# A change to a kernel

A Trainium2 kernel in raw Bass. Each change is traced through the code before it is run; then its result is given, and at the end why.

## The inputs

From the reference program:

~~~python
kernel_name = 'mk_adaln_d1_jaxref_r4_3edea1'
~~~

The reference program's inputs, by name, type and shape:

~~~text
L0_attn_x: float32 [8, 1024, 256]
L0_attn_Wq: float32 [256, 256]
L0_attn_bq: float32 [256]
L0_attn_Wk: float32 [256, 256]
L0_attn_bk: float32 [256]
L0_attn_Wv: float32 [256, 256]
L0_attn_bv: float32 [256]
L0_attn_Wp: float32 [256, 256]
L0_attn_bp: float32 [256]
L0_ffn_wqkv: float32 [2, 256, 1536]
L0_ffn_q_scale: float32 [2, 64]
L0_ffn_k_scale: float32 [2, 64]
L0_ffn_wo: float32 [2, 512, 256]
L0_ffn_ln_g: float32 [2, 256]
L0_ffn_ln_b: float32 [2, 256]
L0_ffn_w1: float32 [2, 256, 1364]
L0_ffn_b1: float32 [2, 1364]
L0_ffn_w2: float32 [2, 682, 256]
L0_ffn_b2: float32 [2, 256]
L0_c: float32 [8, 256]
L0_wmod: float32 [256, 1536]
~~~

## The kernel

This version passes the check below. Parts that the changes do not touch are left out, as marked.

~~~python
from contextlib import ExitStack
import numpy as np
import concourse.bass as bass
from concourse import mybir
F32 = mybir.dt.float32
F32R = mybir.dt.float32r
BF16 = mybir.dt.bfloat16
I32 = mybir.dt.int32
ALU = mybir.AluOpType
ACT = mybir.ActivationFunctionType
AX = mybir.AxisListType
P = 128
B, T, C = 8, 1024, 256
# ... lines 14 to 16 left out
LN_EPS = 1e-5
# ... lines 18 to 44 left out
    def __init__(self, sems, nc, name, per, by=1):
        self.sem, self.per, self.by, self.seen = sems.enter_context(nc.semaphore(name)), per, by, 0
        sems.signals.append(self)
    def at(self, i, n):
        return i * (self.per * self.by) + ((self.per + n) * self.by + 1)
    def before(self, i, n):
        return self.at(i, n - self.per)
class Chain(Signal):
    def start(self, eng, i):
        self.eng, self.i, self.seen = eng, i, 0
    def step(self, ins):
        self.seen += 1
        ins.then_inc(self.sem, 1)
        self.eng.wait_ge(self.sem, self.at(self.i, self.seen))
    def end(self):
        assert self.seen == self.per, (self.seen, self.per)
# ... lines 61 to 64 left out
def newton_rsqrt(eng, chain, y, v, tmp):
    chain.step(eng.tensor_tensor(tmp, y, y, ALU.mult))
    chain.step(eng.scalar_tensor_tensor(out=tmp, in0=tmp, scalar=-0.5, in1=v, op0=ALU.mult, op1=ALU.mult))
    return eng.scalar_tensor_tensor(out=y, in0=tmp, scalar=1.5, in1=y, op0=ALU.add, op1=ALU.mult)
def modulation_stage(nc, sems, c_in, wmod, mod_dram):
    with ExitStack() as ctx:
        sb = lambda name, shape, dt=F32: ctx.enter_context(nc.sbuf_tensor(name, shape, dt))
# ... lines 72 to 169 left out
    start, rate, _ = PASS1_AT[g]
# ... lines 171 to 173 left out
def attention_stage(nc, sems, x_in, w_in, b_in, mod_dram, x1_dram, f_dram, parts_dram, max_dram, turns):
    with ExitStack() as ctx:
        sb = lambda name, shape, dt=F32: ctx.enter_context(nc.sbuf_tensor(name, shape, dt))
        ps = lambda name, shape, dt=F32: ctx.enter_context(nc.psum_tensor(name, shape, dt))
        sig = lambda name, per, by=1: Signal(sems, nc, name, per, by)
        plain = lambda name: sems.enter_context(nc.semaphore(name))
# ... lines 180 to 195 left out
        aggr = sb("a_aggr", [P, TB, 2])
        rstd = sb("a_rstd", [P, TB])
        var = sb("a_var", [P, TB])
        var_tmp = sb("a_var_tmp", [P, TB])
        h_hi = sb("a_h_hi", [P, CK, T], F32R)
        h_lo = sb("a_h_lo", [P, CK, T], F32R)
        qk = sb("a_qk", [P, 2 * CK, T])
# ... lines 203 to 217 left out
        ring = [ps(f"a_ring{n}", [P, 1024]) for n in range(2)]
# ... lines 219 to 221 left out
        NR, NU, NPREP = len(RING_FILLS), LAST * NUNIT, len(PREP_FILLS)
        NT = len(TERMS_Q)
        w_loaded = plain("a_w_loaded")
        const_made = plain("a_const_made")
        hi_split = plain("a_w_hi_split")
# ... lines 227 to 266 left out
        NORM_STEPS, MAXIMA_STEPS = 14, 5
        lead_steps = Chain(sems, nc, "a_lead_steps", NORM_STEPS + MAXIMA_STEPS)
        dve_steps = Chain(sems, nc, "a_dve_steps", 2 * NORM_STEPS + G1 * MAXIMA_STEPS + 2 * G1)
        pool_steps = Chain(sems, nc, "a_pool_steps", 2)
# ... lines 271 to 673 left out
                def take_values(p):
                    slot, full, read, k = ring_slot(("v", p))
                    dve.wait_ge(full.sem, full.at(ahead, k + 1))
                    for t in range(4):
                        ins = dve.tensor_tensor(v_t[:, 4 * p + t, :, 0:D1],
                                                slot[:, t * C:(t + 1) * C].rearrange("p (h d) -> p h d", d=D1),
                                                b_v[:, :].rearrange("p (h d) -> p h d", d=D1), ALU.add)
                    ins.then_inc(read.sem, 1)
# ... lines 682 to 796 left out
H2, D2, WIN = 8, 64, 128
NWIN = T // WIN
PAIRS = H2 // 2
NPP = NWIN * PAIRS
INNER = H2 * D2
HID = C * 4 * 2 // 3
HK = -(-HID // P)
HPAD = HK * P
HLAST = HID - (HK - 1) * P
QK_SCALE = 8.0
NORM_MIN = 1e-12
UNIT = 2
UT = UNIT * WIN
NU = NWIN // UNIT
# ... lines 811 to 815 left out
K_RING = 3
# ... lines 817 to 820 left out
def key_slots(w):
    slots = [u % K_RING for _, u in key_blocks(w)]
# ... lines 823 to 828 stand in the diff
    freqs = np.arange(T, dtype=f)[:, None] * (f(1.0) / f(10000.0) ** (half / f(D2)))[None, :]
    base = (half + f(0.4 * D2)) / f(1.4 * D2)
    scale = base[None, :] ** ((np.arange(T, dtype=f) - f(T // 2)) / f(WIN // 2))[:, None]
    two = lambda a, b: np.concatenate([a, b], axis=1).astype(f)
    cos, sin, scale = two(np.cos(freqs), np.cos(freqs)), two(-np.sin(freqs), np.sin(freqs)), two(scale, scale)
    return np.stack([cos * scale, sin * scale, cos / scale, sin / scale]).astype(f)
def plan_mlp():
    plan = {}
    put = lambda step, *piece: plan.setdefault(step, []).append(piece)
    for u, s in ((-1, FIRST), (0, 13), (1, 21), (2, 29)):
        put(s, "moments", u, None)
        put(s + 1, "norm", u, None)
        put(s + 2, "hT", u, None)
# ... lines 842 to 872 stand in the diff
            slots["ot"].append(("oT", (pp - MEET_LAG) // PAIRS))
        if 0 <= pp - OUT_LAG < NPP and (pp - OUT_LAG) % PAIRS == PAIRS - 1:
            slots["t"].append(("wo", (pp - OUT_LAG) // PAIRS))
    return slots
FILLS = plan_fills()
FILL_AT = {f: (name, n, sum(1 for x in fills[:n] if x[0] != "oT"))
           for name, fills in FILLS.items() for n, f in enumerate(fills)}
def layer_stage(nc, sems, pre, f_in, f_out, tables, wqkv, qs, ks, wo, lg, lb, w1, b1, w2, b2, mod_dram, x1_dram, turns,
                final):
    with ExitStack() as ctx:
        sb = lambda name, shape, dt=F32: ctx.enter_context(nc.sbuf_tensor(f"{pre}_{name}", shape, dt))
        ps = lambda name, shape, dt=F32: ctx.enter_context(nc.psum_tensor(f"{pre}_{name}", shape, dt))
        sig = lambda name, per, by=1: Signal(sems, nc, f"{pre}_{name}", per, by)
        plain = lambda name: sems.enter_context(nc.semaphore(f"{pre}_{name}"))
# ... lines 887 to 891 left out
        tab = sb("tab", [P, 2, 2, NWIN, D2])
        qk_scale = sb("qk_scale", [P, 2, D2])
        ln_g = sb("ln_g", [P, CK])
# ... lines 895 to 902 left out
# ... lines 903 to 911 stand in the diff
        var_log = sb("var_log", [P, UNIT])
        inv = sb("inv", [P, NWIN, 2 * H2])
        inv_tmp = sb("inv_tmp", [P, 2 * H2])
        scale_q = sb("scale_q", [P, NWIN, H2])
# ... lines 916 to 924 left out
        stats = sb("stats", [P, UNIT, 2, 6])
        aggr = sb("aggr", [P, UNIT, 2])
# ... lines 927 to 932 stand in the diff
        ag = sb("ag", [P, HK, 2, UT])
        hid_p = part("hid", [P, HK, UT])
        flat = lambda x, names: x.rearrange(f"p {names} -> p ({names})")
# ... lines 936 to 938 left out
        read = {n: sig(f"read_{n}", len(fills)) for n, fills in FILLS.items()}
        const_made = plain("const_made")
        stage_zero = plain("stage_zero")
        raw_loaded = [plain(f"raw_loaded{n}") for n in range(7)]
        hi_split = plain("hi_split")
# ... lines 944 to 947 left out
# ... lines 948 to 960 stand in the diff
# ... lines 961 to 964 left out
        pairs_met = sig("pairs_met", NPP)
# ... lines 966 to 974 left out
        hid_lo = sig("hid_lo", 2 * NU)
        b2_added = sig("b2_added", NU)
# ... lines 977 to 983 stand in the diff
# ... lines 984 to 992 left out
        sample_before = lambda i, closing: turns - 1 if closing or turns == 1 else (i + (turns - 1)) % turns
        blocks_of = lambda u: slice(UNIT * (u % NU), UNIT * (u % NU) + UNIT)
# ... lines 995 to 1001 stand in the diff
        pieces += [(w1_raw[n], w1_p[0][:, n, :, :], w1_p[1][:, n, :, :]) for n in range(CK)]
# ... lines 1003 to 1005 left out
# ... lines 1006 to 1012 stand in the diff
# ... lines 1013 to 1036 left out
                                 .rearrange("(p m) -> p m", m=1)).then_inc(small_loaded, 16)
            sp.dma_start(b2_r[:, 0, :], b2.partition_broadcast(P)).then_inc(small_loaded, 16)
            def body(i, closing=False):
                before = sample_before(i, closing)
                if final:
                    sp.wait_ge(finished.sem, finished.before(i, NU))
                    sp.dma_start(x1_l[:, :, :], rows_of(x1_dram, before, -1)).then_inc(x1_loaded.sem, 16)
                for pp in range(FIRST, STEPS):
# ... lines 1045 to 1055 left out
                              .then_inc(f_loaded[u // 2].sem, 16)
                    for piece, u, m in pieces_at(pp, closing):
                        if piece != "w2":
                            continue
                        name, n, _ = FILL_AT[(piece, u, m)]
                        if final:
                            sp.wait_ge(finished.sem, finished.at(i, u + 2))
                        else:
                            sp.wait_ge(read[name].sem, read[name].at(i, n + 1))
                        sp.dma_start(rows_of(f_out, before if u < 0 else i, u), fr[:, blocks_of(u), :])\
                          .then_inc(f_stored[u % NU].sem, 16)
# ... lines 1067 to 1078 left out
        def _(pool):
            for raw in w1_raw:
                pool.memset(raw[:, :, HID:HPAD], 0.0).then_inc(stage_zero, 1)
            pool.memset(fr[:, TB - UNIT:TB, :], 0.0).then_inc(stage_zero, 1)
            pool.memset(hs[:, :, :], 0.0).then_inc(stage_zero, 1)
            pool.memset(b1_c[:, :, :], 0.0).then_inc(stage_zero, 1)
            pool.memset(ident[:, :], 0.0).then_inc(const_made, 1)
            pool.memset(mask[:, :, :], 0.0).then_inc(const_made, 1)
            for t in turned:
# ... lines 1088 to 1094 stand in the diff
            pool.affine_select(out=m[:, 0:4:3, :], in_=m[:, 0:4:3, :], compare_op=ALU.is_ge, fill=MASKED,
                               base=0, pattern=[[0, 2], [1, WIN]], channel_multiplier=-1).then_inc(const_made, 1)
            pool.affine_select(out=m[:, 1:3, :], in_=m[:, 1:3, :], compare_op=ALU.is_ge,
                               fill=MASKED, base=0, pattern=[[0, 2], [-1, WIN]], channel_multiplier=1)\
                .then_inc(const_made, 1)
# ... lines 1100 to 1106 left out
            pool.wait_ge(lo_split, TAIL_PIECE + 1)
# ... lines 1108 to 1121 stand in the diff
                def share_out(pp):
                    lo = WIN if pp < PAIRS else 0
                    pool.wait_ge(share_done.sem, share_done.at(i, pp + 1))
                    weights = e[:, pp % E_RING, :, lo:]
# ... lines 1126 to 1132 stand in the diff
                        pool.wait_ge(normed.sem, normed.at(i, u + 2))
# ... lines 1134 to 1136 left out
                    elif piece == "product":
                        for half in range(2):
                            ms = slice(HK // 2 * half, HK // 2 * (half + 1))
                            pool.wait_ge(hid_hi.sem, hid_hi.at(i, 2 * (u + 1) + half + 1))
                            pool.tensor_tensor(hid_p[1][:, ms, :], ag[:, ms, 0, :], hid_p[0][:, ms, :].bitcast(F32),
                                               ALU.subtract).then_inc(hid_lo.sem, 1)
                    elif piece == "w2" and final:
                        name, n, _ = FILL_AT[(piece, u, m)]
                        pool.wait_ge(read[name].sem, read[name].at(i, n + 1))
                        if u >= 0:
                            pool.wait_ge(gate_loaded.sem, gate_loaded.at(i, 1))
                        pool.wait_ge(x1_loaded.sem, x1_loaded.at(i, u + 2))
# ... lines 1149 to 1152 left out
                        pool.tensor_tensor(rows, rows, x1_l[:, :, :], ALU.add).then_inc(finished.sem, 1)
                for pp in range(FIRST, STEPS):
# ... lines 1155 to 1166 stand in the diff
            for n, (raw, hi, lo) in enumerate(pieces):
                act.wait_ge(raw_loaded[n], 16 * n_loads[n])
                act.activation(hi, raw, ACT.Copy).then_inc(hi_split, 1)
# ... lines 1170 to 1175 stand in the diff
                def wait_full(what):
# ... lines 1177 to 1193 stand in the diff
                    act.activation(q_p[0][:, w % 2, :, :].rearrange("p a t -> p (a t)"), src[:, :], ACT.Copy)\
                       .then_inc(q_hi.sem, 1)
                def take_k(w):
# ... lines 1197 to 1209 stand in the diff
                    for hh in range(2):
# ... lines 1211 to 1213 left out
                        ins = act.activation(weights, weights, ACT.Exp, scale=-1.0, bias=bias[:, pp, hh:hh + 1],
                                             accum_out=total[:, pp, hh:hh + 1])
                    ins.then_inc(exp_done.sem, 1)
                def inverse_root(done, k, seeded, out, src, log):
                    act.wait_ge(done.sem, done.at(i, k))
                    act_steps.step(act.activation(log, src, ACT.Ln))
                    act.activation(out, log, ACT.Exp, scale=-0.5).then_inc(seeded.sem, 1)
# ... lines 1221 to 1227 left out
                def piece_of_mlp(piece, u, m):
# ... lines 1229 to 1242 left out
                    elif piece == "product":
                        for half in range(2):
                            ms = slice(HK // 2 * half, HK // 2 * (half + 1))
                            act.wait_ge(multiplied.sem, multiplied.at(i, 2 * (u + 1) + half + 1))
                            act.activation(hid_p[0][:, ms, :], ag[:, ms, 0, :], ACT.Copy).then_inc(hid_hi.sem, 1)
                for pp in range(FIRST, STEPS):
                    if not closing:
                        if pp in (FIRST, F_LATER):
                            half = int(pp == F_LATER)
                            for c in range(CK):
# ... lines 1253 to 1279 stand in the diff
                    act_steps.end()
            def take_turned(eng, i, pp):
                name, n, k = FILL_AT[("et", pp)]
                eng.wait_ge(full[name].sem, full[name].at(i, k + 1))
                if pp >= 2:
                    eng.wait_ge(pairs_met.sem, pairs_met.at(i, pp - 1))
                lo = 1 if pp < PAIRS else 0
                dst = e_t[:, pp % 2, :, :].rearrange("p (h b) t -> p h b t", h=2)[:, :, lo:, :]
                src = bank[name][:, :].rearrange("p (h b t) -> p h b t", h=2, b=2)[:, :, lo:, :]
                eng.activation(dst, src, ACT.Copy).then_inc(read[name].sem, 1)
            loop(act, body)
        @block.tensor
        def _(pe):
            pe.wait_ge(const_made, n_const - 1)
            pe.wait_ge(lo_split, len(pieces))
            def body(i, closing=False):
                def fill(what):
                    name, n, _ = FILL_AT[what]
                    pe.wait_ge(read[name].sem, read[name].at(i, n))
                    return bank[name], full[name].sem
                def read_of(what):
                    name, n, _ = FILL_AT[what]
# ... lines 1302 to 1314 left out
                def project(what, w):
                    if what == "q" and w % 4 == 0:
                        read_of(("fT", w // 4, 0))
                        read_of(("fT", w // 4, 1))
                    slot, done = fill((what, w))
                    at = INNER * "qkv".index(what)
                    for c in range(CK):
                        tok = slice(w * WIN + 1 - c, (w + 1) * WIN + 1 - c)
                        mm = three(slot[:, :], lambda a: turned[a][:, c, tok], lambda b: wqkv_p[b][:, c, at:at + INNER],
                                   c == 0, c == CK - 1)
                    mm.then_inc(done, 1)
                def turn_qk(what, w):
                    a = int(what == "kT")
                    if a:
                        pe.wait_ge(rotated.sem, rotated.at(i, w + 1))
                    else:
                        pe.wait_ge(summed_parts.sem, summed_parts.at(i, 2 * w + 1))
                    slot, done = fill((what, w))
                    for p in range(PAIRS):
                        mm = pe.transpose(slot[:, p * P:(p + 1) * P],
                                          qk_rot[:, a, 2 * p:2 * p + 2, :].rearrange("p h d -> p (h d)"),
                                          ident[:, :])
                    mm.then_inc(done, 1)
# ... lines 1338 to 1406 left out
                for pp in range(FIRST, STEPS):
# ... lines 1408 to 1429 stand in the diff
                        piece_of_mlp(*x)
            loop(pe, body)
        @block.vector
        def _(dve):
            for n, (raw, hi, lo) in enumerate(pieces):
# ... lines 1435 to 1440 stand in the diff
                dve_steps.start(dve, i)
                step = dve_steps.step
                def wait_full(what):
                    name, n, k = FILL_AT[what]
# ... lines 1445 to 1480 stand in the diff
                    w, p = pp // PAIRS, pp % PAIRS
                    lo = WIN if w == 0 else 0
                    for hh in range(2):
                        name, _, _ = FILL_AT[("s", pp, hh)]
                        src, back = bank[name], read[name].sem
# ... lines 1486 to 1489 left out
                def query_lo(w):
                    src, back = wait_full(("qT", w))
                    dve.wait_ge(q_hi.sem, q_hi.at(i, w + 1))
                    hi, lo = (x[:, w % 2, :, :].rearrange("p a t -> p (a t)") for x in q_p)
                    dve.tensor_tensor(lo, src[:, :], hi.bitcast(F32), ALU.subtract).then_inc(back, 1)
                def key_lo(w):
                    src, back = wait_full(("kT", w))
                    dve.wait_ge(k_hi.sem, k_hi.at(i, w + 1))
                    hi, lo = (x[:, :, w % K_RING, :] for x in k_p)
                    dve.tensor_tensor(lo, src[:, :].rearrange("p (a t) -> p a t", a=PAIRS), hi.bitcast(F32),
                                      ALU.subtract).then_inc(back, 1)
# ... lines 1501 to 1520 left out
                    dve.tensor_tensor(o_p[1][:, :, :].rearrange("p a t -> p (a t)"), bank["ot"][:, :],
                                      o_p[0][:, :, :].rearrange("p a t -> p (a t)").bitcast(F32), ALU.subtract)\
                        .then_inc(read["ot"].sem, 1)
# ... lines 1524 to 1528 left out
                def moments(u):
# ... lines 1530 to 1533 left out
                    dve.wait_ge(shifted.sem, count(shifted, min(2 * (w + UNIT), 2 * NWIN - 1)))
                    for t in range(UNIT):
# ... lines 1536 to 1550 stand in the diff
                                                    ALU.subtract, ALU.mult)
                    ins.then_inc(normed.sem, 1)
                def piece_of_mlp(piece, u, m):
# ... lines 1554 to 1557 left out
                    elif piece == "hT":
# ... lines 1559 to 1563 left out
                        dve.sem_inc(back, 1)
                    elif piece == "ag":
                        if m == 0:
                            dve.wait_ge(hid_lo.sem, hid_lo.at(i, 2 * (u + 1)))
                        src, back = wait_full((piece, u, m))
                        dve.wait_ge(gelu_done.sem, gelu_done.at(i, HK * (u + 1) + m + 1))
                        dve.scalar_tensor_tensor(out=ag[:, m, 0, :], in0=src[:, 0:UT], scalar=b1_c[:, 0, m:m + 1],
                                                 in1=ag[:, m, 1, :], op0=ALU.add, op1=ALU.mult).then_inc(back, 1)
                        if m % (HK // 2) == HK // 2 - 1:
                            name, n, _ = FILL_AT[(piece, u, m)]
                            dve.wait_ge(read[name].sem, read[name].at(i, n + 1))
                            dve.sem_inc(multiplied.sem, 1)
                    elif piece == "w2":
                        src, back = wait_full((piece, u, m))
                        dve.wait_ge(b2_added.sem, b2_added.at(i, u + 2))
                        rows = fr[:, blocks_of(u), :].rearrange("p t c -> p (t c)")
                        dve.tensor_tensor(rows, src[:, :], rows, ALU.add).then_inc(back, 1)
                def activated(pp, lo, hi):
                    for x in pieces_at(pp, closing):
                        if x[0] == "ag" and lo <= x[2] < hi:
                            piece_of_mlp(*x)
# ... lines 1585 to 1588 left out
                for pp in range(FIRST, STEPS):
                    if not closing:
# ... lines 1591 to 1594 left out
# ... lines 1595 to 1625 stand in the diff
# ... lines 1626 to 1631 left out
DEPTH = 2
def stage(nc, program, *args):
    with ExitStack() as ctx:
        sems = Semaphores(nc, ctx)
        program(nc, sems, *args)
        clear(nc, sems.all)
def build(nc, ins, tables, out, turns=B):
# ... lines 1639 to 1650 left out
        final = layer == DEPTH - 1
# ... lines 1652 to 1658 left out
    arrays, ins = {}, {}
    for name in _INS:
        arrays[f"in_{name}"] = np.ascontiguousarray(inputs[name])
        ins[name] = nc.dram_tensor(f"in_{name}", arrays[f"in_{name}"].shape, F32, kind="ExternalInput").ap()
# ... lines 1663 to 1668 left out
~~~

## The check

Each version is built for the chip and then run in the instruction-level simulator with its race detector on. The run must end, and the outputs must be finite and agree with the reference within bounds. A version can fail by a data race, a semaphore race, a deadlock, NaN or inf, wrong values, a read of memory that it has not written, or a refusal by the build. The simulator fills memory that was never written with NaN and refuses most reads of bytes that still belong to an earlier tile.

## Change 1, to the kernel above

~~~diff
--- before.py
+++ after.py
@@ -823,6 +823,7 @@
     return slice(slots[0], slots[-1] + 1, max(slots[-1] - slots[0], 1))
 STEPS = NPP + OUT_LAG
 F_LATER = FIRST + 3
+CONSTS = (3.0, -QK_SCALE / 4, LN_EPS)
 def rotary_tables():
     f = np.float32
     half = np.arange(0, D2, 2, dtype=f)
@@ -842,31 +843,38 @@
         for m in range(HK):
             put(s + 3, "ag", u, m)
         put(s + 4, "product", u, None)
-        put(s + 5 + int(u < 0), "w2", u, None)
+        put(s + 6, "w2", u, None)
     assert max(plan) < STEPS and sum(len(x) for x in plan.values()) == NU * (5 + HK)
     return plan
 MLP_AT = plan_mlp()
+PROJECTED_AT = (("q", -6), ("k", -5), ("v", 1))
+TURNED_AT = (("qT", -3), ("kT", -2))
+def window_at(pp, step):
+    w, p = divmod(pp - step, PAIRS)
+    return w if p == 0 and 0 <= w < NWIN else None
 def plan_fills():
-    slots = {name: [] for name in ("p", "t", "s0", "s1", "et", "ot", "m0", "m1")}
-    n_m = 0
+    slots = {name: [] for name in ("t", "s0", "s1", "et", "ot", "r0", "r1", "r2")}
+    n_r = 0
+    def ring(fill):
+        nonlocal n_r
+        slots[f"r{n_r % 3}"].append(fill)
+        n_r += 1
     for pp in range(FIRST, STEPS):
         if pp in (FIRST, F_LATER):
             slots["et"].append(("fT", int(pp == F_LATER), 0))
             slots["ot"].append(("fT", int(pp == F_LATER), 1))
-        for what, step in (("q", -6), ("k", -5), ("v", 0)):
+        for what, step in PROJECTED_AT:
             if (pp - step) % PAIRS == 0 and 0 <= (pp - step) // PAIRS < NWIN:
-                slots["p"].append((what, (pp - step) // PAIRS))
-        if pp % PAIRS == PAIRS - 1 and 0 <= (pp + 1) // PAIRS < NWIN:
-            slots["t"].append(("kT", (pp + 1) // PAIRS))
-        if pp % PAIRS == 2 and 0 <= (pp + 2) // PAIRS < NWIN:
-            slots["t"].append(("qT", (pp + 2) // PAIRS))
+                ring((what, (pp - step) // PAIRS))
+        for what, step in TURNED_AT:
+            if (pp - step) % PAIRS == 0 and 0 <= (pp - step) // PAIRS < NWIN:
+                slots["t"].append((what, (pp - step) // PAIRS))
         if 0 <= pp < NPP:
             for hh in range(2):
                 slots[f"s{hh}"].append(("s", pp, hh))
         for piece, u, m in sorted(MLP_AT.get(pp, ()), key=lambda x: x[0] == "hT"):
             if piece in ("ag", "w2", "hT"):
-                slots[f"m{n_m % 2}"].append((piece, u, m))
-                n_m += 1
+                ring((piece, u, m))
         if 0 <= pp - TURN_LAG < NPP:
             slots["et"].append(("et", pp - TURN_LAG))
         if 0 <= pp - MEET_LAG < NPP and (pp - MEET_LAG) % PAIRS == 0:
@@ -903,9 +911,8 @@
         x1_l = sb("x1_l", [P, UNIT, C]) if final else None
         hs = sb("hs", [P, TB, P])
         turned = part("turned", [P, CK, T + 2])
-        qk = sb("qk", [P, 2, H2, D2])
+        sq = sb("sq", [P, 2, H2, D2])
         rot = sb("rot", [P, 2, H2, D2])
-        sq = rot[:, :, :, :].rearrange("p a h d -> p (a h) d")
         qk_rot = sb("qk_rot", [P, 2, H2, D2])
         sums = sb("sums", [P, NWIN, 2 * H2])
         logs = sb("logs", [P, 2 * H2])
@@ -927,6 +934,9 @@
         var = sb("var", [P, UNIT])
         var_tmp = sb("var_tmp", [P, UNIT])
         rstd = sb("rstd", [P, UNIT])
+        spare = sb("spare", [P, 1])
+        consts = sb("consts", [P, len(CONSTS), 2 * H2])
+        const = lambda value, n: consts[:, CONSTS.index(value), 0:n]
         hn = sb("hn", [P, UNIT, C])
         h_scaled = sb("h_scaled", [P, CK, UT])
         h_t = part("h_t", [P, CK, UT])
@@ -948,13 +958,16 @@
         gate_loaded = sig("gate_loaded", 1, 16)
         x1_loaded = sig("x1_loaded", NU, 16)
         f_hi = sig("f_hi", 4)
-        squared = sig("squared", NWIN)
+        squared = sig("squared", 2 * NWIN)
         summed = sig("summed", NWIN)
-        inv_done = sig("inv_done", NWIN)
+        sums_seen = sig("sums_seen", NWIN)
+        clipped = sig("clipped", NWIN)
         inv_seeded = sig("inv_seeded", NWIN)
+        scale_done = sig("scale_done", NWIN)
+        aggr_done = sig("aggr_done", NU)
         var_done = sig("var_done", NU)
         rstd_seeded = sig("rstd_seeded", NU)
-        turned_parts = sig("turned_parts", NWIN)
+        rstd_done = sig("rstd_done", NU)
         summed_parts = sig("summed_parts", 2 * NWIN)
         rotated = sig("rotated", NWIN)
         exp_done = sig("exp_done", NPP)
@@ -977,7 +990,8 @@
         gated = sig("gated", NU)
         finished = sig("finished", NU)
         f_stored = [sig(f"f_stored{u}", 1, 16) for u in range(NU)]
-        dve_steps = Chain(sems, nc, f"{pre}_dve_steps", 5 * NU + 4 * NWIN)
+        dve_steps = Chain(sems, nc, f"{pre}_dve_steps", NU)
+        pool_steps = Chain(sems, nc, f"{pre}_pool_steps", 3 * NU + 4 * NWIN)
         act_steps = Chain(sems, nc, f"{pre}_act_steps", NU + NWIN)
         prime(nc, sems.signals)
         block = ctx.enter_context(nc.Block())
@@ -995,7 +1009,7 @@
         rows_of = lambda dram, i, u: dram[i, UT * (u % NU):UT * (u % NU + 1), :].rearrange("(t p) c -> p t c", p=P)
         w1_raw = [x[:, 0:2 * HPAD].rearrange("p (a n) -> p a n", a=2) for x in (fr_flat, ag_flat)]
         wqkv_raw = [flat(e[:, :, :, :], "n h s")[:, 0:3 * INNER], flat(v[:, :, :, :], "w h d")]
-        wo_raw = flat(qk[:, :, :, :], "a h d").rearrange("p (k c) -> p k c", c=C)
+        wo_raw = flat(rot[:, :, :, :], "a h d").rearrange("p (k c) -> p k c", c=C)
         w2_raw = ag_flat[:, 2 * HPAD:2 * HPAD + (HK - 1) * C].rearrange("p (k c) -> p k c", c=C)
         w2_tail = flat(hs[:, 0:2, :], "t c")
         pieces = [(wqkv_raw[n], wqkv_p[0][:, n, :], wqkv_p[1][:, n, :]) for n in range(CK)]
@@ -1006,7 +1020,7 @@
         W1_PIECE, TAIL_PIECE = CK, 2 * CK
         n_loads = [2 if W1_PIECE <= n < TAIL_PIECE else 1 for n in range(len(pieces))]
         NSMALL = 4 + 2 + 2 + 4 + 1
-        n_const = 8 + int(final)
+        n_const = 8 + len(CONSTS) + int(final)
         @block.sync
         def _(sp):
             for n in range(CK):
@@ -1088,7 +1102,9 @@
                 pool.memset(t[:, :, 0:1].bitcast(F32), 0.0).then_inc(const_made, 1)
             if final:
                 pool.memset(gate_r[:, :, :], 0.0).then_inc(const_made, 1)
-            pool.wait_ge(const_made, 4 + int(final))
+            for n, value in enumerate(CONSTS):
+                pool.memset(consts[:, n, :], value).then_inc(const_made, 1)
+            pool.wait_ge(const_made, 4 + len(CONSTS) + int(final))
             pool.affine_select(out=ident[:, :], in_=ident[:, :], compare_op=ALU.not_equal, fill=1.0, base=0,
                                pattern=[[-1, P]], channel_multiplier=1).then_inc(const_made, 1)
             m = mask[:, :, :].rearrange("p a (b n) -> p (a b) n", b=2)
@@ -1108,14 +1124,31 @@
             pool.memset(hs[0:1, 0, :], 0.0).then_inc(const_made, 1)
             pool.wait_ge(const_made, n_const)
             def body(i, closing=False):
-                def rotate(w):
-                    pool.wait_ge(turned_parts.sem, turned_parts.at(i, w + 1))
-                    for a in range(2):
-                        pool.tensor_tensor(qk_rot[:, a, :, :], qk_rot[:, a, :, :], rot[:, a, :, :], ALU.add)\
-                            .then_inc(summed_parts.sem, 1)
+                pool_steps.start(pool, i)
+                step = pool_steps.step
+                def rotate(what, w):
+                    name, n, _ = FILL_AT[(what, w)]
+                    pool.wait_ge(read[name].sem, read[name].at(i, n + 1))
+                    a = int(what == "k")
+                    pool.tensor_tensor(qk_rot[:, a, :, :], qk_rot[:, a, :, :], rot[:, a, :, :], ALU.add)\
+                        .then_inc(summed_parts.sem, 1)
+                def clip_sums(w):
+                    pool.wait_ge(summed.sem, summed.at(i, w + 1))
+                    pool.sem_inc(sums_seen.sem, 1)
+                    pool.tensor_scalar(sums[:, w, :], sums[:, w, :], NORM_MIN ** 2, None, ALU.max)\
+                        .then_inc(clipped.sem, 1)
+                def newton(y, v, tmp):
+                    step(pool.tensor_tensor(tmp, y, y, ALU.mult))
+                    step(pool.tensor_tensor(tmp, tmp, v, ALU.mult))
+                    step(pool.tensor_tensor(tmp, const(3.0, tmp.shape[-1]), tmp, ALU.subtract))
+                    return pool.tensor_tensor(y, y, tmp, ALU.mult)
+                def inverse_norms(w):
+                    pool.wait_ge(inv_seeded.sem, inv_seeded.at(i, w + 1))
+                    step(newton(inv[:, w, :], sums[:, w, :], inv_tmp[:, :]))
+                    pool.tensor_tensor(scale_q[:, w, :], inv[:, w, 0:H2], const(-QK_SCALE / 4, H2), ALU.mult)\
+                        .then_inc(scale_done.sem, 1)
                 def scale_k(w):
                     pool.wait_ge(summed_parts.sem, summed_parts.at(i, 2 * w + 2))
-                    pool.wait_ge(inv_done.sem, inv_done.at(i, w + 1))
                     pool.tensor_tensor(qk_rot[:, 1, :, :], qk_rot[:, 1, :, :],
                                        inv[:, w, H2:2 * H2].unsqueeze(2).broadcast_to([P, H2, D2]), ALU.mult)\
                         .then_inc(rotated.sem, 1)
@@ -1126,7 +1159,14 @@
                     pool.tensor_tensor(weights, weights, share[:, pp, :].unsqueeze(2)
                                        .broadcast_to([P, 2, 2 * WIN - lo]), ALU.mult).then_inc(e_done.sem, 1)
                 def piece_of_mlp(piece, u, m):
-                    if piece == "hT":
+                    if piece == "moments":
+                        pool.wait_ge(aggr_done.sem, aggr_done.at(i, u + 2))
+                        pool.tensor_tensor(var[:, :], aggr[:, :, 1], const(LN_EPS, UNIT), ALU.add)\
+                            .then_inc(var_done.sem, 1)
+                    elif piece == "norm":
+                        pool.wait_ge(rstd_seeded.sem, rstd_seeded.at(i, u + 2))
+                        newton(rstd[:, :], var[:, :], var_tmp[:, :]).then_inc(rstd_done.sem, 1)
+                    elif piece == "hT":
                         pool.wait_ge(h_hi.sem, h_hi.at(i, u + 2))
                         pool.tensor_tensor(h_t[1][:, :, :], h_scaled[:, :, :], h_t[0][:, :, :].bitcast(F32),
                                            ALU.subtract).then_inc(h_lo.sem, 1)
@@ -1155,12 +1195,19 @@
                     if not closing:
                         if 0 <= pp - 1 < NPP:
                             share_out(pp - 1)
-                        if pp % PAIRS == 1 and (pp + 3) // PAIRS < NWIN:
-                            rotate((pp + 3) // PAIRS)
-                        if pp % PAIRS == 2 and 0 <= (pp + 2) // PAIRS < NWIN:
-                            scale_k((pp + 2) // PAIRS)
+                        w = window_at(pp, -4)
+                        if w is not None:
+                            rotate("q", w)
+                            clip_sums(w)
+                        w = window_at(pp, -3)
+                        if w is not None:
+                            rotate("k", w)
+                            inverse_norms(w)
+                            scale_k(w)
                     for x in pieces_at(pp, closing):
                         piece_of_mlp(*x)
+                if not closing:
+                    pool_steps.end()
             loop(pool, body)
         @block.scalar
         def _(act):
@@ -1170,6 +1217,8 @@
             act.wait_ge(const_made, n_const - 1)
             act.wait_ge(lo_split, len(pieces))
             act.wait_ge(small_loaded, 16 * NSMALL)
+            act.mul(ln_g[:, :], ln_g[:, :], 0.5).then_inc(hi_split, 1)
+            act.wait_ge(hi_split, len(pieces) + 1)
             act.preload_act_table_set("natural_log_exp_and_others")
             def body(i, closing=False):
                 act_steps.start(act, i)
@@ -1177,17 +1226,11 @@
                     name, n, k = FILL_AT[what]
                     act.wait_ge(full[name].sem, full[name].at(i, k + 1))
                     return bank[name], read[name].sem
-                def take_projected(what, w):
-                    src, back = wait_full((what, w))
-                    if what == "v":
-                        if w >= 3:
-                            act.wait_ge(pairs_met.sem, pairs_met.at(i, PAIRS * (w - 1)))
-                        act.activation(v[:, w % 3, :, :].rearrange("p h d -> p (h d)"), src[:, :], ACT.Copy)\
-                            .then_inc(back, 1)
-                        return
-                    if w and what == "q":
-                        act.wait_ge(turned_parts.sem, turned_parts.at(i, w))
-                    act.activation(qk[:, int(what == "k"), :, :].rearrange("p h d -> p (h d)"), src[:, :], ACT.Copy)\
+                def take_values(w):
+                    src, back = wait_full(("v", w))
+                    if w >= 3:
+                        act.wait_ge(pairs_met.sem, pairs_met.at(i, PAIRS * (w - 1)))
+                    act.activation(v[:, w % 3, :, :].rearrange("p h d -> p (h d)"), src[:, :], ACT.Copy)\
                         .then_inc(back, 1)
                 def take_q(w):
                     src, _ = wait_full(("qT", w))
@@ -1197,13 +1240,11 @@
                     src, _ = wait_full(("kT", w))
                     act.activation(k_p[0][:, :, w % K_RING, :], src[:, :].rearrange("p (a t) -> p a t", a=PAIRS),
                                    ACT.Copy).then_inc(k_hi.sem, 1)
-                def square(w):
-                    _, n, _ = FILL_AT[("k", w)]
-                    act.wait_ge(read["p"].sem, read["p"].at(i, n + 1))
+                def square(what, w):
+                    src, _ = wait_full((what, w))
                     if w:
-                        act.wait_ge(summed_parts.sem, summed_parts.at(i, 2 * w))
-                    act.activation(sq.rearrange("p h d -> p (h d)"),
-                                   qk[:, :, :, :].rearrange("p a h d -> p (a h d)"), ACT.Square)\
+                        act.wait_ge(summed.sem, summed.at(i, w))
+                    act.activation(sq[:, int(what == "k"), :, :].rearrange("p h d -> p (h d)"), src[:, :], ACT.Square)\
                         .then_inc(squared.sem, 1)
                 def exponentials(pp):
                     lo = WIN if pp < PAIRS else 0
@@ -1253,27 +1294,25 @@
                                 src, _ = wait_full(("fT", half, c))
                                 act.activation(turned[0][:, c, 1 + 512 * half:513 + 512 * half], src[:, :], ACT.Copy)\
                                     .then_inc(f_hi.sem, 1)
-                        if pp % PAIRS == 2 and (pp + 6) // PAIRS < NWIN:
-                            take_projected("q", (pp + 6) // PAIRS)
-                        if pp % PAIRS == 3 and (pp + 5) // PAIRS < NWIN:
-                            take_projected("k", (pp + 5) // PAIRS)
-                        if pp % PAIRS == 0 and 0 <= pp < NPP:
-                            take_projected("v", pp // PAIRS)
-                        if pp % PAIRS == 2 and 0 <= (pp + 2) // PAIRS < NWIN:
-                            take_q((pp + 2) // PAIRS)
+                        for what, at in PROJECTED_AT:
+                            w = window_at(pp, at)
+                            if w is not None and what == "v":
+                                take_values(w)
+                            elif w is not None:
+                                square(what, w)
                         if 0 <= pp < NPP:
                             exponentials(pp)
                         if 0 <= pp - TURN_LAG < NPP and pp % 4 != 3:
                             take_turned(act, i, pp - TURN_LAG)
-                        if pp % PAIRS == 0 and (pp + 4) // PAIRS < NWIN:
-                            w = (pp + 4) // PAIRS
-                            inverse_root(summed, w + 1, inv_seeded, inv[:, w, :], sums[:, w, :], logs[:, :])
                         if 0 <= pp - MEET_LAG < NPP and (pp - MEET_LAG) % PAIRS == PAIRS - 1:
                             values_hi((pp - MEET_LAG) // PAIRS)
-                        if pp % PAIRS == 3 and 0 <= (pp + 1) // PAIRS < NWIN:
-                            take_k((pp + 1) // PAIRS)
-                        if pp % PAIRS == 3 and (pp + 5) // PAIRS < NWIN:
-                            square((pp + 5) // PAIRS)
+                        if window_at(pp, -3) is not None:
+                            take_q(window_at(pp, -3))
+                        if window_at(pp, -2) is not None:
+                            take_k(window_at(pp, -2))
+                        w = window_at(pp, -4)
+                        if w is not None:
+                            inverse_root(clipped, w + 1, inv_seeded, inv[:, w, :], sums[:, w, :], logs[:, :])
                     for x in pieces_at(pp, closing):
                         piece_of_mlp(*x)
                 if not closing:
@@ -1408,22 +1447,18 @@
                     if not closing:
                         if pp in (FIRST, F_LATER):
                             turn_f(int(pp == F_LATER))
-                        if pp % PAIRS == 2 and (pp + 6) // PAIRS < NWIN:
-                            project("q", (pp + 6) // PAIRS)
-                        if pp % PAIRS == 3 and (pp + 5) // PAIRS < NWIN:
-                            project("k", (pp + 5) // PAIRS)
-                        if pp % PAIRS == 0 and 0 <= pp < NPP:
-                            project("v", pp // PAIRS)
+                        for what, at in PROJECTED_AT:
+                            if window_at(pp, at) is not None:
+                                project(what, window_at(pp, at))
                         if 0 <= pp < NPP:
                             scores(pp)
-                        if pp % PAIRS == 2 and 0 <= (pp + 2) // PAIRS < NWIN:
-                            turn_qk("qT", (pp + 2) // PAIRS)
                         if 0 <= pp - TURN_LAG < NPP:
                             turn_weights(pp - TURN_LAG)
                         if 0 <= pp - MEET_LAG < NPP:
                             meet_values(pp - MEET_LAG)
-                        if pp % PAIRS == 3 and 0 <= (pp + 1) // PAIRS < NWIN:
-                            turn_qk("kT", (pp + 1) // PAIRS)
+                        for what, at in TURNED_AT:
+                            if window_at(pp, at) is not None:
+                                turn_qk(what, window_at(pp, at))
                         if 0 <= pp - OUT_LAG < NPP and (pp - OUT_LAG) % PAIRS == PAIRS - 1:
                             project_out((pp - OUT_LAG) // PAIRS)
                     for x in sorted(pieces_at(pp, closing), key=lambda x: x[0] == "hT"):
@@ -1435,6 +1470,7 @@
                 dve.wait_ge(hi_split, n + 1)
                 dve.tensor_tensor(lo, raw, hi.bitcast(F32), ALU.subtract).then_inc(lo_split, 1)
             dve.wait_ge(small_loaded, 16 * NSMALL)
+            dve.wait_ge(hi_split, len(pieces) + 1)
             dve.wait_ge(tab_made, 4)
             dve.wait_ge(const_made, n_const)
             def body(i, closing=False):
@@ -1445,36 +1481,31 @@
                     dve.wait_ge(full[name].sem, full[name].at(i, k + 1))
                     return bank[name], read[name].sem
                 def sum_squares(w):
-                    dve.wait_ge(squared.sem, squared.at(i, w + 1))
-                    step(dve.reduce_sum(sums[:, w, :], sq, AX.X))
-                    dve.tensor_scalar(sums[:, w, :], sums[:, w, :], NORM_MIN ** 2, None, ALU.max)\
+                    dve.wait_ge(squared.sem, squared.at(i, 2 * w + 2))
+                    dve.reduce_sum(sums[:, w, :], sq[:, :, :, :].rearrange("p a h d -> p (a h) d"), AX.X)\
                        .then_inc(summed.sem, 1)
-                def rotation_products(w, beside):
-                    _, n, _ = FILL_AT[("k", w)]
-                    dve.wait_ge(read["p"].sem, read["p"].at(i, n + 1))
-                    name, _, k = FILL_AT[("kT", w - 1)] if w else FILL_AT[("fT", 0, 1)]
+                def rotation_products(what, w, beside=lambda n: None):
+                    a = int(what == "k")
+                    src, back = wait_full((what, w))
+                    dve.wait_ge(squared.sem, squared.at(i, 2 * w + a + 1))
+                    name, _, k = FILL_AT[(what + "T", w - 1)] if w else FILL_AT[("fT", 0, 1)]
                     dve.wait_ge(full[name].sem, full[name].at(i, k + 1))
-                    cos = tab[:, :, 0, w, :].unsqueeze(2).broadcast_to([P, 2, H2, D2])
-                    dve.tensor_tensor(qk_rot[:, :, :, :], qk[:, :, :, :], cos, ALU.mult)
+                    x = src[:, :].rearrange("p (h d) -> p h d", h=H2)
+                    cos = tab[:, a, 0, w, :].unsqueeze(1).broadcast_to([P, H2, D2])
+                    dve.tensor_tensor(qk_rot[:, a, :, :], x, cos, ALU.mult)
                     beside(0)
-                    for a in range(2):
-                        x = qk[:, a, :, :].rearrange("p h (r d) -> p h r d", r=2)[:, :, ::-1, :]
-                        sin = tab[:, a, 1, w, :].rearrange("p (r d) -> p r d", r=2).unsqueeze(1)\
-                            .broadcast_to([P, H2, 2, D2 // 2])
-                        ins = dve.tensor_tensor(rot[:, a, :, :].rearrange("p h (r d) -> p h r d", r=2), x, sin,
-                                                ALU.mult)
-                        if a:
-                            ins.then_inc(turned_parts.sem, 1)
-                        beside(1 + a)
-                def inverse_norms(w):
-                    dve.wait_ge(inv_seeded.sem, inv_seeded.at(i, w + 1))
-                    newton_rsqrt(dve, dve_steps, inv[:, w, :], sums[:, w, :], inv_tmp[:, :]).then_inc(inv_done.sem, 1)
-                    dve.wait_ge(inv_done.sem, inv_done.at(i, w + 1))
-                    step(dve.tensor_scalar(scale_q[:, w, :], inv[:, w, 0:H2], -QK_SCALE, None, ALU.mult))
+                    x = src[:, :].rearrange("p (h r d) -> p h r d", h=H2, r=2)[:, :, ::-1, :]
+                    sin = tab[:, a, 1, w, :].rearrange("p (r d) -> p r d", r=2).unsqueeze(1)\
+                        .broadcast_to([P, H2, 2, D2 // 2])
+                    dve.tensor_tensor(rot[:, a, :, :].rearrange("p h (r d) -> p h r d", r=2), x, sin, ALU.mult)\
+                       .then_inc(back, 1)
+                    beside(1)
                 def scores_met(pp):
                     if pp >= E_RING:
                         _, _, k = FILL_AT[("et", pp - E_RING)]
                         dve.wait_ge(full["et"].sem, full["et"].at(i, k + 1))
+                    if pp % PAIRS == 0:
+                        dve.wait_ge(scale_done.sem, scale_done.at(i, pp // PAIRS + 1))
                     for hh in range(2):
                         wait_full(("s", pp, hh))
                 def row_tops(pp):
@@ -1536,15 +1567,13 @@
                         dve.bn_stats(stats[:, t, 0, :], fr[:, w + t, 0:P])
                         ins = dve.bn_stats(stats[:, t, 1, :], hs[:, w + t, :])
                     step(ins)
-                    dve.memset(var_tmp[:, 0:1], 0.0)
+                    dve.memset(spare[:, :], 0.0)
                     for t in range(UNIT):
                         ins = dve.bn_aggr(aggr[:, t, :], stats[:, t, :, :].rearrange("p a s -> p (a s)"))
-                    step(ins)
-                    dve.tensor_scalar(var[:, :], aggr[:, :, 1], LN_EPS, None, ALU.add).then_inc(var_done.sem, 1)
+                    ins.then_inc(aggr_done.sem, 1)
                 def norm(u):
                     w = UNIT * (u % NU)
-                    dve.wait_ge(rstd_seeded.sem, rstd_seeded.at(i, u + 2))
-                    step(newton_rsqrt(dve, dve_steps, rstd[:, :], var[:, :], var_tmp[:, :]))
+                    dve.wait_ge(rstd_done.sem, rstd_done.at(i, u + 2))
                     for t in range(UNIT):
                         for src, cols in ((fr[:, w + t, 0:P], slice(0, P)), (hs[:, w + t, :], slice(P, C))):
                             ins = dve.tensor_scalar(hn[:, t, cols], src, aggr[:, t, 0:1], rstd[:, t:t + 1],
@@ -1595,31 +1624,34 @@
                         if 0 <= pp - 1 < NPP:
                             shares(pp - 1)
                         if pp == 0:
-                            dve.memset(var_tmp[:, 0:1], 0.0)
+                            dve.memset(spare[:, :], 0.0)
                         if 0 <= pp < NPP:
                             row_tops(pp)
-                        if pp % PAIRS == 2 and 0 <= (pp + 2) // PAIRS < NWIN:
-                            query_lo((pp + 2) // PAIRS)
                     if pp < 0:
                         late_pieces(pp)
                     if closing:
                         activated(pp, 0, 3)
                     else:
-                        if pp % PAIRS == 0 and (pp + 4) // PAIRS < NWIN:
-                            sum_squares((pp + 4) // PAIRS)
-                            rotation_products((pp + 4) // PAIRS, lambda n: activated(pp, n, n + 1))
+                        w = window_at(pp, -5)
+                        if w is not None:
+                            rotation_products("q", w)
+                        w = window_at(pp, -4)
+                        if w is not None:
+                            sum_squares(w)
+                            rotation_products("k", w, lambda n: activated(pp, n, n + 1))
+                            activated(pp, 2, 3)
                         else:
                             activated(pp, 0, 3)
-                        if pp % PAIRS == 1 and (pp + 3) // PAIRS < NWIN:
-                            inverse_norms((pp + 3) // PAIRS)
                     activated(pp, 3, HK)
                     if not closing:
                         if 0 <= pp - TURN_LAG < NPP and pp % 4 == 3:
                             take_turned(pp - TURN_LAG)
                         if 0 <= pp - MEET_LAG < NPP and (pp - MEET_LAG) % PAIRS == PAIRS - 1:
                             values_lo((pp - MEET_LAG) // PAIRS)
-                        if pp % PAIRS == 3 and 0 <= (pp + 1) // PAIRS < NWIN:
-                            key_lo((pp + 1) // PAIRS)
+                        if window_at(pp, -3) is not None:
+                            query_lo(window_at(pp, -3))
+                        if window_at(pp, -2) is not None:
+                            key_lo(window_at(pp, -2))
                         if 0 <= pp - OUT_LAG < NPP and (pp - OUT_LAG) % PAIRS == PAIRS - 1:
                             add_attention((pp - OUT_LAG) // PAIRS)
                     if pp >= 0:
~~~

### Trace

1. Hunks in order.
- `CONSTS` holds 3.0, -2.0, 1e-5. `w2` moves to `s + 6` for every unit.
- `plan_fills` drops slots `p`, `m0`, `m1` and deals projections and MLP fills over `r0`, `r1`, `r2`. `v` moves from step 0 to step 1, `qT` to -3 and `kT` to -2.
- SBUF: `qk` goes, `sq` becomes its own tensor, `spare` and `consts` are new, and `wo_raw` now lies in `rot`.
- Signals: `squared` is doubled. `sums_seen`, `clipped`, `scale_done`, `aggr_done`, `rstd_done` and `pool_steps` are new. `inv_done` and `turned_parts` go. `dve_steps` shrinks to NU.
- Pool: memsets of `consts`, clipping, Newton steps, `scale_q`, variance plus epsilon.
- ACT: halves `ln_g`, squares straight from PSUM, copies only `v`.
- PE: steps taken from the tables.
- DVE: rotates q and k separately out of PSUM, and waits for `scale_done` and `rstd_done`.

2. Does the changed Newton formula keep the numbers? It now gives `y*(3 - y*y*v)`, twice the former result. For q and k both norms double, and `-QK_SCALE / 4` = -2 gives -2·2·2 = -8, the former factor. For the norm, `rstd` doubles and `act.mul(ln_g[:, :], ln_g[:, :], 0.5)` halves once, outside `body`. ACT and DVE both wait for `len(pieces) + 1`. The use of `ln_g` is left out, but the scales balance.

3. Are the new operands legal? Pool reads `sums`, `inv`, `var`, `aggr`, `consts`, all SBUF; the Trainium skill's PSUM page bars that engine only from PSUM. `const(LN_EPS, UNIT)` is [P,2], as is `aggr[:, :, 1]`. `const(3.0, 16)` fits 2*H2 = 16. The memsets of `consts` are covered by `pool.wait_ge(const_made, n_const)`. `rot` has 1024 fp32 per partition, which is four rows of 256 for `wo_raw`. Removing `qk` pays for `sq`, so growth is about 200 bytes plus padding.

4. Chain counts. DVE has one `step(ins)` per `moments`, 4 = NU. Pool has 3 per norm (12) plus, per window, three in `newton` and one around it (32), which is `3 * NU + 4 * NWIN`. These agree.

5. Is `rot`/`qk_rot` reuse ordered? DVE for q of window w waits for `full` of `("qT", w-1)`. PE turned that after `summed_parts`, so Pool's add is done. For k it waits for `("kT", w-1)`, after `rotated`. `sq` reuse waits on `summed.at(i, w)`. In PSUM, the DVE read of the bank waits on `squared.at(i, 2 * w + a + 1)`, so ACT and DVE do not meet in one bank. These close.

6. What is FIRST, whose definition is left out? The old loops must project q of window 0 at pp = -6, so FIRST is at most -6. Old DVE code at pp % 4 == 0 had no lower bound on `(pp + 4) // PAIRS`; at pp = -8 it would look up `("k", -1)`, which does not exist. So FIRST is -6 or -7. Take -6 first.

7. Ring order by hand, FIRST = -6, HK = 6.
- pp -6: q0 in r0, n=0. pp -5: k0 in r1, n=0. pp -4: hT(-1) in r2, n=0.
- pp -3: ag0 r0 n=1, ag1 r1 n=1, ag2 r2 n=1, ag3 r0 n=2, ag4 r1 n=2, ag5 r2 n=2.
- pp -2: q1 r0. pp -1: k1 r1. pp 0: w2(-1) r2 n=3.

8. Does an ordinary turn run? PE's ag0 waits for one read of r0, released by DVE's q0 rotation at pp -5. ag1 needs k0's release, which DVE gives at pp -4. In the middle, pp 16: q5, k5, hT, then ag0 to ag5. DVE's k5 rotation calls `beside(0)` between its two products; ag0 needs only q5's slot, freed at pp 15. ag1 needs k5's slot, released by `.then_inc(back, 1)` before `beside(1)`. No cycle. `scale_done` for window w comes from Pool at pp 4w-3, before DVE needs it at 4w.

9. What of the closing call? `body(i, closing=False)` and `sample_before` show a final pass for unit -1 of the last sample. On PE the projections stand under `if not closing:`, while `for x in sorted(pieces_at(pp, closing), ...)` still runs. Formerly m0 and m1 held MLP fills only, and unit -1's eight fills came first, so skipping the rest left a proper prefix. Now q0, k0, q1, k1 sit among those fills on the same semaphores.

10. Values. After the prime and `turns` full bodies, `read["r0"]` stands at `at(turns, 0)`. In closing, PE issues hT in r2: `read["r2"].at(i, 0)` is met. Then ag0: `name, n, _ = FILL_AT[what]` gives r0, n = 1, and `pe.wait_ge(read[name].sem, read[name].at(i, n))` needs one more than the current value.

11. Who could supply that increment? It belongs to q0's `.then_inc(back, 1)` in `rotation_products("q", 0)`, under the `else:` of `if closing:` on DVE. Its source fill, `project("q", 0)`, is skipped too. The next r0 increment is DVE's own ag0, which waits for `full["r0"].at(i, 2)`, with no fill issued. PE and DVE therefore stand still, then ACT, whose gelu needs ag0, and the last `w2` store behind them. Each wait is for a value that no instruction still able to run reaches.

12. Does FIRST = -7 rescue it? hT is then at -5 and ag at -4, still after q0 (-6) and k0 (-5). Same shortfall. The `loop` helper and a few lines near the bodies are left out, but nothing printed makes up for the skipped fills, and `fill` and `wait_full` use the plain full-sample counts.

13. Minor: `sums_seen` is incremented 8 times per body and no printed line waits on it; harmless. `max(plan)` = 35 needs OUT_LAG above 3, which is left out; unit 0's moments at 13 follow attention output at 7 + OUT_LAG, so a larger lag fits.

14. Weighing: arithmetic, operand rules and ordinary-turn ordering hold. The closing pass of a layer stage looks certain to stop at PE's ag0 wait on `read["r0"]`, on every schedule. The forecast is a deadlock, with leftover doubt only for the unseen loop helper.

Verdict before the run: it deadlocks (chance of passing: 13 in 100).

### Result

The version deadlocked.

~~~text
DeadlockException: Deadlock detected!
simulate(): machine quiescent with 40 timeline(s) still parked — deadlock:
  core 0 I-4813: parked on SemWait { wait: SyncWait { sync_type: semaphore, id: 202, ant_name: Some("b0_read_r2"), wait_mode: sem_ge_imm, wait_value: Some(167), wait_reg: None }, receive_overhead_ns: 0 }
  core 0 I-5394: parked on SemWait { wait: SyncWait { sync_type: semaphore, id: 247, ant_name: Some("b0_hid_hi"), wait_mode: sem_ge_imm, wait_value: Some(74), wait_reg: None }, receive_overhead_ns: 35 }
  core 0 I-6198: parked on SemWait { wait: SyncWait { sync_type: semaphore, id: 192, ant_name: Some("b0_full_r0"), wait_mode: sem_ge_imm, wait_value: Some(174), wait_reg: None }, receive_overhead_ns: 8 }
[cut]
~~~

## Trying a fix

Steps 9 to 11 name it. In the closing body (i = 8), `b0_full_r0` 174 is ag0's `at(8, 2)`, `b0_hid_hi` 74 Pool's first product, `b0_read_r2` 167 SP's `w2`; PE's line is cut. The skipped q0, k0, q1, k1 need both counts, which PE alone can supply.

~~~diff
--- before.py
+++ after.py
@@ -1462,4 +1462,12 @@
                         if 0 <= pp - OUT_LAG < NPP and (pp - OUT_LAG) % PAIRS == PAIRS - 1:
                             project_out((pp - OUT_LAG) // PAIRS)
+                    elif pp <= FIRST + 6:
+                        for what, at in PROJECTED_AT:
+                            w = window_at(pp, at)
+                            if w is not None:
+                                name, _, _ = FILL_AT[(what, w)]
+                                _, done = fill((what, w))
+                                pe.sem_inc(done, 1)
+                                pe.sem_inc(read[name].sem, 1)
                     for x in sorted(pieces_at(pp, closing), key=lambda x: x[0] == "hT"):
                         piece_of_mlp(*x)
~~~

In closing, PE counts each skipped projection up to unit -1's `w2` as filled and read, in ring order. `fill` first waits for every earlier read of that slot, so both increments follow the ones other waits counted, and ag0, ag1, ag3 and ag4 find their counts. The risks are `sem_inc` on PE, printed only for Pool and DVE, and a race in the ordinary turns that the deadlock hid. Neither looks likely. Chance of passing: 77 in 100.

The patched version passed the check.

The run confirms that the closing pass ends and the ordinary turns race nowhere; the patched version was not run on a chip. The patch cures the fault and gives up no overlap in ordinary turns. "which PE alone can supply" is false if read as only PE: DVE could raise `read`, or the closing indices could be renumbered. "The skipped q0, k0, q1, k1 need both counts" is too wide: in closing, only q0 stands before the ag fills of r0 and only k0 before those of r1. q1 and k1 come after the last closing fill of r0 and r1, and `w2` is in r2, so no closing wait needs their counts; counting them does no harm. `FIRST + 6` repeats by hand `w2`'s place in `plan_mlp` and must be checked again if that moves.

## Why change 1 failed

The deciding rule is the code's own counting: an index n from `FILL_AT` holds only in a pass that counts every earlier fill of that slot. In the passing kernel m0 and m1 held MLP fills only, unit -1's eight first, so closing ran a proper prefix.

A chip would hang too: by the code the remaining instructions that would raise the semaphore stand behind each other's waits, and the Trainium skill's "Debugging Trainium Hangs" lists unsatisfiable waits as a cause. Not run there.

The trace in hindsight. The forecast was right, by the true cause; steps 9 to 11 decided it.

Step 1 is false in "`w2` moves to `s + 6` for every unit": unit -1 was already there through `int(u < 0)`; only units 0 to 2 move. Step 8 is false in "pp 16: q5, k5, hT, then ag0 to ag5": q5 is filled at 14, k5 and hT at 15, and only the six ag fills at 16. Its no-cycle result stands. Step 6 is false in "So FIRST is -6 or -7": at pp = -7 the old Pool loop, whose test `pp % PAIRS == 1 and (pp + 3) // PAIRS < NWIN` has no lower bound, would call `rotate(-1)` and raise `summed_parts` twice more than its `2 * NWIN` per body, so the passing kernel needs FIRST = -6.

Steps 6, 12 and 13 rested on the left-out FIRST, `loop` and OUT_LAG. The values 174, 74 and 167 settle that i is 8 in the closing pass, and the stop shows that `loop` supplies no missing increments; FIRST = -7, which step 12 tries, would give the same counts. The patched version, which adds only the skipped counts on PE, passed.

To carry over. When fills of different kinds are merged into one ring counted by a fixed list, check every pass that runs only some of them, such as a closing call: each wait index must count just the fills issued in that pass, or the pass must count as done the skipped ones that stand before a fill it issues in the same slot.
